# A change to a kernel

A Trainium2 kernel in raw Bass for eight cores. Each change is traced through the code before it is run; then its result is given, and at the end why.

## The inputs

The reference program's inputs, by name, type and shape, before any split over the cores:

~~~text
x: float32 [1, 16, 2048, 2048]
L0_conv_w: float32 [1, 16, 16]
L0_conv_qw1: float32 [1, 2048, 1, 2, 16]
L0_conv_qw2: float32 [1, 2048, 1, 2, 16]
L0_conv_kw1: float32 [1, 2048, 1, 2, 16]
L0_conv_kw2: float32 [1, 2048, 1, 2, 16]
L0_conv_qdd: float32 [1, 2048, 1, 16]
L0_conv_kdd: float32 [1, 2048, 1, 16]
L1_conv_qw1: float32 [1, 2048, 1, 2, 16]
L1_conv_qw2: float32 [1, 2048, 1, 2, 16]
L1_conv_kw1: float32 [1, 2048, 1, 2, 16]
L1_conv_kw2: float32 [1, 2048, 1, 2, 16]
L1_conv_qdd: float32 [1, 2048, 1, 16]
L1_conv_kdd: float32 [1, 2048, 1, 16]
L1_conv_w: float32 [1, 16, 16]
~~~

## The kernel

This version passes the check below. Lines that stand in the diff are not repeated here, as marked.

~~~python
from contextlib import ExitStack
import concourse.bass as bass
from concourse import mybir
ALU = mybir.AluOpType
ACT = mybir.ActivationFunctionType
AX = mybir.AxisListType
F32 = mybir.dt.float32
P = 128
LAYERS = 2
RANK = 2
CORES = 8
TB = 128
SB = 2
MATS = TB
BATCHES = TB // MATS
PIECES = 1
SIDE = 128
PAIRS = SIDE // SB
GROUP = 8
# ... lines 20 to 27 stand in the diff
PARTS = 2
PHASES = (("k", 0), ("q", 0), ("q", 1), ("k", 1))
def build(nc, x, base, q_factors, k_factors, out):
    STRIPS, HALVES = x.shape[:2]
    M = base.shape[2]
# ... lines 33 to 161 stand in the diff
            second = factor[:, :, FIRSTS:].rearrange("p r (f n) -> p r f n", f=RANK)
            eng.wait_ge(factors_loaded[b][i % DEPTH], (i // DEPTH + 1) * 16)
            if i:
                eng.wait_ge(built[b], i)
            eng.tensor_tensor(diag, same_m[:, :].rearrange("p (o n) -> p o n", o=1).broadcast_to([P, count, M]),
                              of_diag, ALU.mult).then_inc(multiplied_out[b], 1)
            eng.tensor_tensor(second, second, first, ALU.mult).then_inc(multiplied_out[b], 1)
            if kind == "q":
                eng.wait_ge(base_ready, 1)
                eng.wait_ge(multiplied_out[b], i * 2 + 1)
# ... lines 172 to 185 stand in the diff
            if kind == "k":
                return buf[:, b * GROUP_PAIRS:(b + 1) * GROUP_PAIRS, :, :]
            return buf[:, :, b * GROUP:(b + 1) * GROUP, :]
        def products(p, b):
            v = prod[:, b % SLOTS, :, :]
            if PHASES[p][0] == "k":
                return v.rearrange("p (a w) t -> p a t w", w=SB)
# ... lines 193 to 258 stand in the diff
        def _(pool):
            pool.memset(ident[:, :], 0.0).then_inc(ident_zero, 1)
            pool.wait_ge(ident_zero, 1)
# ... lines 262 to 363 stand in the diff
    from concourse.bass_utils import run_bass_kernel_spmd
    _, M, T, S = inputs["x"].shape
    E = P // M
    HALVES = T // E // TB
    STRIPS = S // CORES // SB
    arrays = [{} for _ in range(CORES)]
    nc = bacc.Bacc("TRN2", target_bir_lowering=False, num_devices=1)
    def dram(name, every):
        for core, a in enumerate(every):
            arrays[core][name] = a
        return nc.dram_tensor(name, every[0].shape, F32, kind="ExternalInput").ap()
    def layers(part):
        return np.stack([np.asarray(inputs[f"L{l}_conv_{part}"]) for l in range(LAYERS)]).squeeze()
    def own(a):
        return [np.ascontiguousarray(c) for c in a]
    xs = np.asarray(inputs["x"]).reshape(M, E, HALVES, BATCHES, MATS, CORES, STRIPS, SB)
    x = dram("x_tiles", own(xs.transpose(5, 6, 2, 3, 0, 1, 4, 7).reshape(CORES, STRIPS, HALVES, BATCHES, P, MATS, SB)))
    base = dram("base", [np.repeat(layers("w"), E, axis=1)] * CORES)
    def factors(kind):
        first = np.concatenate([layers(kind + "w1"), layers(kind + "dd")[:, :, None]], axis=2)
        second = layers(kind + "w2")
        first = first.transpose(3, 0, 1, 2)
        second = np.broadcast_to(second.reshape(1, *second.shape[:2], RANK * M), (*first.shape[:3], RANK * M))
        return np.concatenate([first, second], axis=3)
    q = factors("q").reshape(M, LAYERS, E, HALVES, PIECES, -1).transpose(1, 3, 4, 0, 2, 5)
    q_factors = dram("q_factors", [np.ascontiguousarray(q).reshape(LAYERS, HALVES, PIECES, P, -1)] * CORES)
    k = factors("k").reshape(M, LAYERS, CORES, STRIPS, PIECES, -1).transpose(2, 1, 3, 4, 0, 5)
    k_factors = dram("k_factors", own(np.repeat(k, E, axis=4)))
    out = nc.dram_tensor("out_tiles", x.shape, F32, kind="ExternalOutput").ap()
    build(nc, x, base, q_factors, k_factors, out)
    r = run_bass_kernel_spmd(nc, arrays, core_ids=list(range(CORES)))
    ys = np.stack([r.results[c]["out_tiles"] for c in range(CORES)])
    ys = ys.reshape(CORES, STRIPS, HALVES, BATCHES, M, E, MATS, SB).transpose(4, 5, 2, 3, 6, 0, 1, 7)
    return np.ascontiguousarray(ys).reshape(1, M, T, S)
~~~

## The check

Each version is built for the chip and then run in the instruction-level simulator with its race detector on. The run must end, and the outputs must be finite and agree with the reference within bounds. A version can fail by a data race, a semaphore race, a deadlock, NaN or inf, wrong values, a read of memory that it has not written, or a refusal by the build. The simulator fills memory that was never written with NaN and refuses most reads of bytes that still belong to an earlier tile.

## Change 1, to the kernel above

~~~diff
--- before.py
+++ after.py
@@ -20,8 +20,11 @@
 GROUPS = SIDE // GROUP
 GROUP_PAIRS = GROUP // SB
 SLOTS = 4
-ROUNDS = GROUPS // SLOTS
-PIECE = 2 * GROUP
+ROUND = GROUP * SLOTS
+ROUNDS = SIDE // ROUND
+RINGS = 2
+STAGES = 8
+AHEAD = STAGES - RINGS
 FIRSTS = RANK + 1
 DEPTH = 3
 WARMUPS = 9
@@ -33,129 +36,78 @@
     FACTORS = FIRSTS + RANK * M
     E = P // M
     BLOCKS = STRIPS // PAIRS
-    CL = BLOCKS * SIDE
     TILES = [(h, bl) for h in range(HALVES) for bl in range(BLOCKS)]
+    STEPS = [(tile, p, r) for tile in range(len(TILES)) for p in range(len(PHASES)) for r in range(ROUNDS)]
     assert x.shape[2] == 1 and TB == SIDE
-    def pieces(kind, layer, which):
-        return [(kind, layer, which, range(n, n + PIECE)) for n in range(0, SIDE, PIECE)]
-    k00, k01, k10, k11 = (pieces("k", l, bl) for l in range(LAYERS) for bl in range(BLOCKS))
-    q00, q10 = pieces("q", 0, 0), pieces("q", 1, 0)
-    k00[:1] = [("k", 0, 0, range(GROUP)), ("k", 0, 0, range(GROUP, PIECE))]
-    dve_builds = {"start": k00[:1]}
-    pool_builds = {"start": k00[1:2]}
-    def at(builds, tile, phase, *by_round):
-        for r, some in enumerate(by_round):
-            builds[tile, phase, r] = list(some)
-    at(dve_builds, 0, 0, [k00[2], k00[3], k00[4], k00[5], k00[6]], [], [q00[1], q00[2], k00[7], k00[8]], [q00[3], q00[4]])
-    at(pool_builds, 0, 0, [], [q00[0]], [], [])
-    at(dve_builds, 0, 1, [q00[5]], [q00[7]], [q10[0], k10[0]], [k10[1]])
-    at(pool_builds, 0, 1, [q00[6]], [], [q10[1], q10[2], q10[3]], [k10[2]])
-    at(dve_builds, 0, 2, [q10[4]], [q10[6], k10[3], k10[4]], [q10[7], k10[6], k10[7]], [k01[0], k01[1]])
-    at(pool_builds, 0, 2, [q10[5]], [k10[5]], [], [])
-    at(dve_builds, 0, 3, [k01[2]], [k01[3]], [k01[5]], [k01[6]])
-    at(pool_builds, 0, 3, [], [k01[4]], [], [k01[7]])
-    for bl in range(1, BLOCKS):
-        for p in (1, 2):
-            at(pool_builds, bl, p, *([piece] for piece in pieces("k", 1, bl)[(p - 1) * ROUNDS:p * ROUNDS]))
-    for h in range(1, HALVES):
-        q0, q1 = pieces("q", 0, h), pieces("q", 1, h)
-        at(dve_builds, h * BLOCKS - 1, 2, q0[:2], q0[2:4], q0[4:6], q0[6:])
-        at(dve_builds, h * BLOCKS, 1, q1[:1], q1[1:2], q1[2:3], q1[3:4])
-        at(dve_builds, h * BLOCKS, 2, q1[4:6], q1[6:])
-    other_spreaders = {
-        (0, 0, 0): ("dve", "pool", "dve", "act"),
-        (0, 0, 1): ("pool", "pool", "pool", "act"),
-        (0, 1, 2): ("act", "act", "act", "act"),
-        (0, 2, 0): ("pool", "act", "act", "act"),
-    }
-    def in_order(builds):
-        return [p for k in sorted(builds, key=lambda k: (-1,) if k == "start" else k) for p in builds[k]]
-    dve_order, pool_order = in_order(dve_builds), in_order(pool_builds)
-    def built_in(tile):
-        keys = [(tile, p, r) for p in range(len(PHASES)) for r in range(ROUNDS)]
-        return [piece for k in keys for builds in (dve_builds, pool_builds) for piece in builds.get(k, ())]
+    def table_of(step):
+        tile, p, r = STEPS[step]
+        kind, layer = PHASES[p]
+        return kind, layer, TILES[tile][kind == "k"], r
+    first_step = {}
+    for step in range(len(STEPS)):
+        first_step.setdefault(table_of(step), step)
+    fresh = [step for step in range(len(STEPS)) if first_step[table_of(step)] == step]
+    again = [step for step in range(len(STEPS)) if step not in fresh]
+    whole, early, late = range(ROUND), range(ROUND // 2), range(ROUND // 2, ROUND)
+    dve_steps = (1, 3)
+    items = {"dve": [(0, early)] + [(step, whole) for step in dve_steps]}
+    items["pool"] = [(0, late)] + [(step, whole) for step in fresh if step and step not in dve_steps]
     with ExitStack() as ctx:
         def sb(name, shape):
             return ctx.enter_context(nc.sbuf_tensor(name, shape, F32))
         def sem(name):
             return ctx.enter_context(nc.semaphore(name))
         tiles_sb = [sb(f"tile{h}", [P, PAIRS, SIDE, SB]) for h in range(2)]
-        q_table = sb("q_table", [P, LAYERS, SIDE, M])
-        k_table = sb("k_table", [P, LAYERS, CL, M])
-        ring = sb("ring", [P, SLOTS, GROUP, P])
+        ring = sb("ring", [P, RINGS, ROUND, M, E])
+        table = sb("table", [P, STAGES, ROUND, M])
         ident = sb("ident", [P, P])
         same_e = sb("same_e", [P, E])
         same_m = sb("same_m", [P, M])
         base_sb = sb("base_sb", [P, LAYERS, M])
-        factors = {b: sb(f"{b}_factors", [P, DEPTH, PIECE, FACTORS]) for b in ("dve", "pool")}
-        diags = {b: sb(f"{b}_diag", [P, PIECE, M]) for b in ("dve", "pool")}
+        factors = {b: sb(f"{b}_factors", [P, DEPTH, ROUND, FACTORS]) for b in items}
+        diags = {b: sb(f"{b}_diag", [P, ROUND, M]) for b in items}
+        tables = nc.dram_tensor("tables", [len(fresh), P, ROUND, M], F32).ap()
         prod = ctx.enter_context(nc.psum_tensor("prod", [P, SLOTS, GROUP, P], F32))
         base_loaded = sem("base_loaded")
         x_loaded = [sem(f"x_loaded{c}") for c in range(GROUPS)]
         stored = [sem(f"stored{c}") for c in range(GROUPS)]
-        factors_loaded = {b: [sem(f"{b}_factors_loaded{i}") for i in range(DEPTH)] for b in ("dve", "pool")}
+        factors_loaded = {b: [sem(f"{b}_factors_loaded{i}") for i in range(DEPTH)] for b in items}
         ident_zero = sem("ident_zero")
         ident_ready = sem("ident_ready")
         masks_ready = sem("masks_ready")
         base_ready = sem("base_ready")
         warmed = sem("warmed")
-        multiplied_out = {b: sem(f"{b}_multiplied_out") for b in ("dve", "pool")}
-        summed = {b: sem(f"{b}_summed") for b in ("dve", "pool")}
-        built = {b: sem(f"{b}_built") for b in ("dve", "pool")}
-        filled = [sem(f"filled{s}") for s in range(SLOTS)]
+        multiplied_out = {b: sem(f"{b}_multiplied_out") for b in items}
+        summed = {b: sem(f"{b}_summed") for b in items}
+        built = {b: sem(f"{b}_built") for b in items}
+        saved = [sem(f"saved{i}") for i in range(STAGES)]
+        reloaded = [sem(f"reloaded{i}") for i in range(STAGES)]
+        filled = [sem(f"filled{i}") for i in range(RINGS)]
         multiplied = sem("multiplied")
         act_evac = sem("act_evac")
         dve_evac = sem("dve_evac")
         part_multiplied = sem("part_multiplied")
         part_added = sem("part_added")
-        def batch(tile, p, b):
+        def group(tile, p, b):
             return (tile * len(PHASES) + p) * GROUPS + b
         def evacuated(tile, p, b):
             return (act_evac, dve_evac)[p % 2], (tile * 2 + p // 2) * GROUPS + b + 1
-        def fills(tile, p, r):
-            return (tile * len(PHASES) + p) * ROUNDS + r + 1
-        def piece_of(tile, p, r, s):
-            kind, layer = PHASES[p]
-            which = TILES[tile][kind == "k"]
-            first = (r * SLOTS + s) * GROUP
-            return next(x for x in dve_order + pool_order if x[:3] == (kind, layer, which) and first in x[3])
-        def piece_built(piece):
-            b, order = ("dve", dve_order) if piece in dve_order else ("pool", pool_order)
-            return built[b], order.index(piece) + 1
-        def entries(kind, layer, which, those):
-            first = those.start + (which * SIDE if kind == "k" else 0)
-            return (q_table if kind == "q" else k_table)[:, layer, first:first + len(those), :]
-        def spreader(tile, p, r, s):
-            if (tile, p, r) == (0, 0, 0):
-                return ("dve", "dve", "pool", "act")[s]
-            if (tile, p, r) in other_spreaders:
-                return other_spreaders[tile, p, r][s]
-            if s < 2:
-                return "pool"
-            return "dve" if s == 2 and (r == 0 or p % 2 == 0) else "act"
-        def ready_to_spread(eng, tile, p, r, s):
-            g = batch(tile, p, r * SLOTS + s)
-            eng.wait_ge(*piece_built(piece_of(tile, p, r, s)))
-            if g >= SLOTS:
-                eng.wait_ge(multiplied, g - SLOTS + 1)
-        def to_spread(tile, p, r, s):
-            first = (r * SLOTS + s) * GROUP
-            src = entries(*piece_of(tile, p, r, s)[:3], range(first, first + GROUP))
-            return src, ring[:, s, :, :].rearrange("p j (n e) -> p j n e", e=E)
-        def spread(eng, tile, p, r, s):
-            shape = [P, GROUP, M, E]
-            ready_to_spread(eng, tile, p, r, s)
-            src, dst = to_spread(tile, p, r, s)
-            eng.tensor_tensor(dst, src.rearrange("p j (n o) -> p j n o", o=1).broadcast_to(shape),
-                              same_e[:, :].rearrange("p (a b e) -> p a b e", a=1, b=1).broadcast_to(shape),
-                              ALU.mult).then_inc(filled[s], 1)
-        def slots_of(name, tile, p, r):
-            return [s for s in range(SLOTS) if spreader(tile, p, r, s) == name]
-        def make(eng, b, order, piece):
-            kind, layer, which, those = piece
-            i, count = order.index(piece), len(those)
-            sums = sum(2 if o[0] == "q" else 1 for o in order[:i])
-            table, diag = entries(*piece), diags[b][:, :count, :]
+        def filled_by(step, those=whole):
+            n = step // RINGS + 1 + (2 if step % RINGS == 0 else 0)
+            return filled[step % RINGS], 2 if those == early else n
+        def built_by(step, those):
+            b = "dve" if (step, those) in items["dve"] else "pool"
+            return built[b], items[b].index((step, those)) + 1
+        def slot_count(some, step):
+            return sum(s % STAGES == step % STAGES and s <= step for s in some)
+        def saved_by(step):
+            return saved[step % STAGES], slot_count(fresh, step) * 16
+        def make(eng, b, i):
+            step, those = items[b][i]
+            kind, layer = table_of(step)[:2]
+            count = len(those)
+            sums = sum(2 if table_of(o)[0] == "q" else 1 for o, _ in items[b][:i])
+            entries, diag = table[:, step % STAGES, those.start:those.stop, :], diags[b][:, :count, :]
             factor = factors[b][:, i % DEPTH, :count, :]
             first = factor[:, :, :RANK].rearrange("p r (f o) -> p r f o", o=1).broadcast_to([P, count, RANK, M])
             of_diag = factor[:, :, RANK:FIRSTS].broadcast_to([P, count, M])
@@ -172,14 +124,25 @@
                 eng.tensor_tensor(diag, diag, base_sb[:, layer, :].rearrange("p (o n) -> p o n", o=1).broadcast_to(
                     [P, count, M]), ALU.add).then_inc(summed[b], 1)
                 sums += 1
-                if which:
-                    tile = which * BLOCKS - 1
-                    for s in range(SLOTS):
-                        eng.wait_ge(filled[s], fills(tile, PHASES.index((kind, layer)), (those.stop - 1) // (SLOTS * GROUP)))
+            if step >= STAGES:
+                eng.wait_ge(*filled_by(step - STAGES))
+                if step - STAGES in fresh:
+                    eng.wait_ge(*saved_by(step - STAGES))
             eng.wait_ge(multiplied_out[b], i * 2 + 2)
-            eng.tensor_tensor(table, second[:, :, 0, :], second[:, :, 1, :], ALU.add).then_inc(summed[b], 1)
+            eng.tensor_tensor(entries, second[:, :, 0, :], second[:, :, 1, :], ALU.add).then_inc(summed[b], 1)
             eng.wait_ge(summed[b], sums + 1)
-            eng.tensor_tensor(table, table, diag, ALU.add).then_inc(built[b], 1)
+            eng.tensor_tensor(entries, entries, diag, ALU.add).then_inc(built[b], 1)
+        def ready_to_spread(eng, step, those):
+            if step >= RINGS:
+                tile, p, r = STEPS[step - RINGS]
+                eng.wait_ge(multiplied, group(tile, p, r * SLOTS + SLOTS - 1) + 1)
+            if step in fresh:
+                eng.wait_ge(*built_by(step, those))
+            else:
+                eng.wait_ge(reloaded[step % STAGES], slot_count(again, step) * 16)
+        def to_spread(step, those, e):
+            return (ring[:, step % RINGS, those.start:those.stop, :, e],
+                    table[:, step % STAGES, those.start:those.stop, :])
         def tile_of(tile, p, b):
             kind, layer = PHASES[p]
             buf = tiles_sb[(tile + 1 - layer) % 2]
@@ -193,66 +156,89 @@
             return v.rearrange("p t (a w) -> p a t w", w=SB)
         part_pairs = GROUP_PAIRS // PARTS
         def in_parts(tile, p, b):
-            return batch(tile, p, b) >= batch(len(TILES), 0, 0) - SLOTS
+            return group(tile, p, b) >= group(len(TILES), 0, 0) - SLOTS
         def parts_of(b):
             first = (b - (GROUPS - SLOTS)) * PARTS + 1
             return [(first + i, slice(i * part_pairs, (i + 1) * part_pairs)) for i in range(PARTS)]
         block = ctx.enter_context(nc.Block())
         @block.sync
         def _(sp):
-            loads = {"dve": 0, "pool": 0}
             def strips(of, tile, those):
                 h, bl = TILES[tile]
                 first = bl * PAIRS
                 return of[first + those.start:first + those.stop, h, 0, :, :, :].rearrange("a p t w -> p a t w")
             def load_x(tile, c):
-                sp.dma_start(tiles_sb[tile % 2][:, c * GROUP_PAIRS:(c + 1) * GROUP_PAIRS, :, :],
-                             strips(x, tile, slice(c * GROUP_PAIRS, (c + 1) * GROUP_PAIRS))
-                             ).then_inc(x_loaded[c], 16)
-            def load_factors(b, piece):
-                kind, layer, which, those = piece
-                i, count = loads[b], len(those)
-                assert (dve_order, pool_order)[b == "pool"][i] == piece
-                loads[b] += 1
+                those = slice(c * GROUP_PAIRS, (c + 1) * GROUP_PAIRS)
+                sp.dma_start(tiles_sb[tile % 2][:, those, :, :], strips(x, tile, those)).then_inc(x_loaded[c], 16)
+            def store(tile, c):
+                first = c * GROUP_PAIRS
+                if not in_parts(tile, 3, c):
+                    sp.wait_ge(*evacuated(tile, 3, c))
+                    sp.dma_start(strips(out, tile, slice(first, first + GROUP_PAIRS)), tile_of(tile, 3, c)
+                                 ).then_inc(stored[c], 16)
+                    return
+                for n, part in parts_of(c):
+                    sp.wait_ge(part_added, n)
+                    sp.dma_start(strips(out, tile, slice(first + part.start, first + part.stop)),
+                                 tile_of(tile, 3, c)[:, part, :, :]).then_inc(stored[c], 16)
+            def load_factors(b, i):
+                step, those = items[b][i]
+                kind, layer, which, r = table_of(step)
                 if i >= DEPTH:
                     sp.wait_ge(built[b], i - DEPTH + 1)
-                dst = factors[b][:, i % DEPTH, :count, :].rearrange("p r f -> p (r f)")
+                dst = factors[b][:, i % DEPTH, :len(those), :].rearrange("p r f -> p (r f)")
+                first = r * ROUND + those.start
                 if kind == "q":
-                    src = q_factors[layer, which, 0][:, those.start * FACTORS:those.stop * FACTORS]
+                    src = q_factors[layer, which, 0][:, first * FACTORS:(first + len(those)) * FACTORS]
                 else:
-                    first = (which * SIDE + those.start) // SB
-                    src = k_factors[layer, first:first + count // SB, 0, :, :].rearrange("a p f -> p a f")
+                    first = (which * SIDE + first) // SB
+                    src = k_factors[layer, first:first + len(those) // SB, 0, :, :].rearrange("a p f -> p a f")
                     dst = dst.rearrange("p (a f) -> p a f", f=SB * FACTORS)
                 sp.dma_start(dst, src).then_inc(factors_loaded[b][i % DEPTH], 16)
-            def load(*what):
-                for v in what:
-                    if isinstance(v, int):
-                        load_x(0, v)
-                    else:
-                        load_factors("dve" if v in dve_order else "pool", v)
-            load(k00[0], k00[1], 0, k00[2], k00[3], 1, 2, 3, 4, k00[4], 5, k00[5], k00[6])
+            def save(step):
+                for those in (early, late) if step == 0 else (whole,):
+                    sp.wait_ge(*built_by(step, those))
+                sp.dma_start(tables[fresh.index(step)], table[:, step % STAGES, :, :]
+                             ).then_inc(saved[step % STAGES], 16)
+            def reload(step):
+                sp.wait_ge(*filled_by(step - STAGES))
+                if step - STAGES in fresh:
+                    sp.wait_ge(*saved_by(step - STAGES))
+                origin = first_step[table_of(step)]
+                sp.wait_ge(*saved_by(origin))
+                sp.dma_start(table[:, step % STAGES, :, :], tables[fresh.index(origin)]
+                             ).then_inc(reloaded[step % STAGES], 16)
+            load_factors("dve", 0)
+            load_factors("pool", 0)
+            load_x(0, 0)
+            load_factors("dve", 1)
+            load_x(0, 1)
+            load_factors("pool", 1)
+            load_x(0, 2)
             sp.dma_start(base_sb[:, :, :], base.rearrange("l p n -> p l n")).then_inc(base_loaded, 16)
-            load(q00[0], 6, 7, q00[1], q00[2], 8, 9, 10, k00[7], k00[8], 11, 12, 13, q00[3], 14, 15, q00[4],
-                 q00[5], q00[6], q00[7], q10[0], k10[0], q10[1], q10[2], q10[3], k10[1], k10[2], q10[4],
-                 q10[5], q10[6], k10[3], k10[4], k10[5], q10[7], k10[6], k10[7], k01[0], k01[1], k01[2],
-                 k01[3], k01[4], k01[5], k01[6], k01[7])
-            for tile in range(len(TILES)):
-                for c in range(GROUPS):
-                    if tile + 1 < len(TILES):
-                        sp.wait_ge(multiplied, batch(tile, 3, c) + 1)
-                        load_x(tile + 1, c)
-                    if not in_parts(tile, 3, c):
-                        sp.wait_ge(*evacuated(tile, 3, c))
-                        sp.dma_start(strips(out, tile, slice(c * GROUP_PAIRS, (c + 1) * GROUP_PAIRS)),
-                                     tile_of(tile, 3, c)).then_inc(stored[c], 16)
-                        continue
-                    for n, part in parts_of(c):
-                        sp.wait_ge(part_added, n)
-                        first = c * GROUP_PAIRS
-                        sp.dma_start(strips(out, tile, slice(first + part.start, first + part.stop)),
-                                     tile_of(tile, 3, c)[:, part, :, :]).then_inc(stored[c], 16)
-                for piece in built_in(tile + 1):
-                    load(piece)
+            load_x(0, 3)
+            load_factors("dve", 2)
+            load_x(0, 4)
+            load_factors("pool", 2)
+            for c in range(5, 9):
+                load_x(0, c)
+            load_factors("pool", 3)
+            for c in range(9, GROUPS):
+                load_x(0, c)
+            for step, (tile, p, r) in enumerate(STEPS):
+                if step in fresh:
+                    save(step)
+                later = step + AHEAD
+                if later in again:
+                    reload(later)
+                elif (later, whole) in items["pool"] and items["pool"].index((later, whole)) > DEPTH:
+                    load_factors("pool", items["pool"].index((later, whole)))
+                if p == 3:
+                    for c in range(r * SLOTS, (r + 1) * SLOTS):
+                        if tile + 1 < len(TILES):
+                            sp.wait_ge(multiplied, group(tile, p, c) + 1)
+                            load_x(tile + 1, c)
+                        store(tile, c)
             for c in range(GROUPS):
                 sp.wait_ge(stored[c], (len(TILES) + (PARTS - 1) * in_parts(len(TILES) - 1, 3, c)) * 16)
         @block.gpsimd
@@ -262,102 +248,103 @@
             pool.affine_select(out=ident[:, :], in_=ident[:, :], compare_op=ALU.not_equal, fill=1.0,
                                base=0, pattern=[[-1, P]], channel_multiplier=1).then_inc(ident_ready, 1)
             pool.wait_ge(masks_ready, 2)
-            def builds(key):
-                for piece in pool_builds.get(key, ()):
-                    make(pool, "pool", pool_order, piece)
-            builds("start")
-            for tile in range(len(TILES)):
-                for p in range(len(PHASES)):
-                    for r in range(ROUNDS):
-                        for s in slots_of("pool", tile, p, r):
-                            spread(pool, tile, p, r, s)
-                        builds((tile, p, r))
+            for i in range(len(items["pool"])):
+                make(pool, "pool", i)
         @block.vector
         def _(dve):
+            def spread(step, those, es):
+                ready_to_spread(dve, step, those)
+                for e in es:
+                    dst, src = to_spread(step, those, e)
+                    last = dve.tensor_scalar(dst, src, same_e[:, e:e + 1], None, ALU.mult)
+                last.then_inc(filled[step % RINGS], 1)
+            def evacuate(tile, p, b):
+                there = tile_of(tile, p, b)
+                if in_parts(tile, p, b):
+                    for n, part in parts_of(b):
+                        dve.wait_ge(part_multiplied, n)
+                        dve.tensor_tensor(there[:, part, :, :], products(p, b)[:, part, :, :], there[:, part, :, :],
+                                          ALU.add).then_inc(part_added, 1)
+                    return
+                dve.wait_ge(multiplied, group(tile, p, b) + 1)
+                dve.tensor_tensor(there, products(p, b), there, ALU.add).then_inc(dve_evac, 1)
             dve.wait_ge(ident_ready, 1)
             dve.tensor_reduce(same_m[:, :], ident[:, :].rearrange("p (m e) -> p m e", e=E), AX.X, ALU.add
                               ).then_inc(masks_ready, 1)
             dve.tensor_reduce(same_e[:, :], ident[:, :].rearrange("p (m e) -> p e m", e=E), AX.X, ALU.add
                               ).then_inc(masks_ready, 1)
             dve.wait_ge(masks_ready, 2)
-            def builds(key):
-                for piece in dve_builds.get(key, ()):
-                    make(dve, "dve", dve_order, piece)
-            def evacuate(tile, p, b):
-                there = tile_of(tile, p, b)
-                if in_parts(tile, p, b):
-                    for n, part in parts_of(b):
-                        dve.wait_ge(part_multiplied, n)
-                        dve.tensor_tensor(there[:, part, :, :], products(p, b)[:, part, :, :], there[:, part, :, :], ALU.add
-                                          ).then_inc(part_added, 1)
-                    return
-                dve.wait_ge(multiplied, batch(tile, p, b) + 1)
-                dve.tensor_tensor(there, products(p, b), there, ALU.add).then_inc(dve_evac, 1)
-            builds("start")
-            for tile in range(len(TILES)):
-                for p in range(0, len(PHASES), 2):
-                    for r in range(ROUNDS):
-                        for s in slots_of("dve", tile, p, r):
-                            spread(dve, tile, p, r, s)
-                        builds((tile, p, r))
-                        if (tile, p, r) == (0, 0, 0):
-                            dve.wait_ge(base_loaded, 16)
-                            dve.tensor_tensor(base_sb[:, :, :], base_sb[:, :, :],
-                                              same_m[:, :].rearrange("p (o n) -> p o n", o=1).broadcast_to([P, LAYERS, M]),
-                                              ALU.add).then_inc(base_ready, 1)
-                    for s in slots_of("dve", tile, p + 1, 0):
-                        spread(dve, tile, p + 1, 0, s)
-                    dve.wait_ge(*evacuated(tile, p, GROUPS - 1))
-                    for r in range(ROUNDS):
-                        builds((tile, p + 1, r))
-                        for s in range(SLOTS):
-                            evacuate(tile, p + 1, r * SLOTS + s)
+            make(dve, "dve", 0)
+            spread(0, early, range(E // 2))
+            for step, (tile, p, r) in enumerate(STEPS):
+                if step + 1 in dve_steps:
+                    make(dve, "dve", dve_steps.index(step + 1) + 1)
+                if p % 2 == 0:
+                    spread(step + 1, whole, range(E))
+                if step == 0:
+                    dve.wait_ge(base_loaded, 16)
+                    dve.tensor_tensor(base_sb[:, :, :], base_sb[:, :, :],
+                                      same_m[:, :].rearrange("p (o n) -> p o n", o=1).broadcast_to([P, LAYERS, M]),
+                                      ALU.add).then_inc(base_ready, 1)
+                if p % 2:
+                    if r == 0:
+                        dve.wait_ge(*evacuated(tile, p - 1, GROUPS - 1))
+                    for s in range(SLOTS):
+                        evacuate(tile, p, r * SLOTS + s)
         @block.scalar
         def _(act):
+            def spread(step, those, es):
+                ready_to_spread(act, step, those)
+                for e in es:
+                    dst, src = to_spread(step, those, e)
+                    last = act.activation(dst, src, ACT.Copy, scale=same_e[:, e:e + 1])
+                last.then_inc(filled[step % RINGS], 1)
             def evacuate(tile, p, b):
                 if p == 0 and tile:
                     act.wait_ge(stored[b], tile * 16)
-                act.wait_ge(multiplied, batch(tile, p, b) + 1)
+                act.wait_ge(multiplied, group(tile, p, b) + 1)
                 act.activation(tile_of(tile, p, b), products(p, b), ACT.Copy).then_inc(act_evac, 1)
             act.wait_ge(masks_ready, 2)
-            act.activation(ring[:, SLOTS - 1, 0, :1], same_e[:, :1], ACT.Copy).then_inc(warmed, 1)
+            act.activation(ring[:, 1, 0, :1, 0], same_e[:, :1], ACT.Copy).then_inc(warmed, 1)
             act.wait_ge(warmed, 1)
-            for tile in range(len(TILES)):
-                for p in range(len(PHASES)):
-                    for r in range(ROUNDS):
-                        for s in slots_of("act", tile, p, r):
-                            ready_to_spread(act, tile, p, r, s)
-                            src, dst = to_spread(tile, p, r, s)
-                            for e in range(E):
-                                last = act.activation(dst[:, :, :, e], src, ACT.Copy, scale=same_e[:, e:e + 1])
-                            last.then_inc(filled[s], 1)
-                        if p % 2 == 0:
-                            for s in range(SLOTS):
-                                evacuate(tile, p, r * SLOTS + s)
+            spread(0, early, range(E // 2, E))
+            spread(0, late, range(E))
+            for step, (tile, p, r) in enumerate(STEPS):
+                if p % 2 == 0:
+                    for s in range(SLOTS):
+                        evacuate(tile, p, r * SLOTS + s)
+                elif step + 1 < len(STEPS):
+                    spread(step + 1, whole, range(E))
         @block.tensor
         def _(pe):
             pe.wait_ge(ident_ready, 1)
             for j in range(WARMUPS):
                 pe.matmul(prod[:, SLOTS - 1, j % GROUP, :], ident[:, :], ident[:, :], start=True, stop=True)
-            for tile in range(len(TILES)):
-                for p, (kind, layer) in enumerate(PHASES):
-                    src = tiles_sb[(tile + layer) % 2]
-                    for b in range(GROUPS):
-                        s, g = b % SLOTS, batch(tile, p, b)
-                        pe.wait_ge(filled[s], fills(tile, p, b // SLOTS))
-                        if g >= SLOTS:
-                            pe.wait_ge(*evacuated(*divmod((g - SLOTS) // GROUPS, len(PHASES)), (g - SLOTS) % GROUPS))
-                        if p == 0:
-                            pe.wait_ge(x_loaded[b], tile * 16 + 16)
-                        if p == 2:
-                            pe.wait_ge(*evacuated(tile, 1, b))
-                        for j in range(b * GROUP, (b + 1) * GROUP):
-                            cols = src[:, j // SB, :, j % SB] if kind == "k" else src[:, :, j, :]
-                            last = pe.matmul(prod[:, s, j % GROUP, :], ring[:, s, j % GROUP, :], cols, start=True, stop=True)
-                            if in_parts(tile, p, b) and (j + 1) % (part_pairs * SB) == 0:
-                                last.then_inc(part_multiplied, 1)
-                        if not in_parts(tile, p, b):
-                            last.then_inc(multiplied, 1)
+            for step, (tile, p, r) in enumerate(STEPS):
+                kind, layer = PHASES[p]
+                src = tiles_sb[(tile + layer) % 2]
+                for s in range(SLOTS):
+                    b = r * SLOTS + s
+                    g = group(tile, p, b)
+                    if step == 0 and s == 0:
+                        pe.wait_ge(*filled_by(0, early))
+                    elif s == 0 or (step == 0 and s * GROUP == late.start):
+                        pe.wait_ge(*filled_by(step))
+                    if g >= SLOTS:
+                        pe.wait_ge(*evacuated(*divmod((g - SLOTS) // GROUPS, len(PHASES)), (g - SLOTS) % GROUPS))
+                    if p == 0:
+                        pe.wait_ge(x_loaded[b], tile * 16 + 16)
+                    if p == 2:
+                        pe.wait_ge(*evacuated(tile, 1, b))
+                    for j in range(GROUP):
+                        at = b * GROUP + j
+                        cols = src[:, at // SB, :, at % SB] if kind == "k" else src[:, :, at, :]
+                        last = pe.matmul(prod[:, s, j, :], ring[:, step % RINGS, s * GROUP + j, :, :].rearrange(
+                            "p n e -> p (n e)"), cols, start=True, stop=True)
+                        if in_parts(tile, p, b) and (j + 1) % (part_pairs * SB) == 0:
+                            last.then_inc(part_multiplied, 1)
+                    if not in_parts(tile, p, b):
+                        last.then_inc(multiplied, 1)
 def kernel(**inputs):
     import numpy as np
     import concourse.bacc as bacc
~~~

### Trace

**Step 1. Hunks in order.**
- Constants: ROUND = 32, ROUNDS = 4, RINGS = 2, STAGES = 8, AHEAD = 6. PIECE goes.
- Schedule: piece lists are replaced by `STEPS`, `fresh`, `again`, `items`.
- Buffers: q_table and k_table go. `ring` is [P,2,32,M,E] and `table` is [P,8,32,M]. Factors and diags widen to 32, and a DRAM `tables` appears.
- Semaphores: `saved` and `reloaded` (8 each) are new, and `filled` is cut to 2.
- make: new slot waits, and `entries` lies in `table`.
- sync: save, reload, and a changed load order.
- gpsimd: makes only.
- vector and scalar: spread by `e`, plus the ACT warm-up write, now to `ring[:, 1, 0, :1, 0]`.
- tensor: walks steps and waits on `filled_by`.

**Step 2. Space.** The old unpack of four piece lists over LAYERS x BLOCKS gives BLOCKS = 2. M = 16, E = 8 is the largest power of two for which the old sizes fit. The new bytes per partition are tiles 131072, ring 32768, table 16384, factors 2·3·32·35·4 = 26880, diags 4096, ident 512, same_e 32, same_m 64 and base 128. They sum to 211936. The Trainium skill gives about 208 KiB usable, which is 212992. The old sum was 212832, so the new one fits.

**Step 3. Fresh and again.** HALVES = T // E // TB = 2, giving four tiles and 64 steps. Fresh steps are 0-19, 28-31 and 36-43. The pool items are (0, late), 2, 4..19, 28..31, 36..43, which makes 30. DVE holds (0, early), 1 and 3. Range equality makes `index` and `in` work, so `built_by(0, late)` is pool 1 and `built_by(3, whole)` is dve 3.

**Step 4. Can SP and the pool block each other?**
- SP preloads pool items 0-3; item 3 waits for built[pool] >= 1.
- SP step 0 saves step 0, then loads item 4 after built >= 2. SP step 12 loads item 16 (step 18) after built >= 14, which is step 15. That step needs filled_by(7) and saved_by(7), both reachable before step 12 is stored.
- SP step 14 reloads step 20. It needs filled_by(12), which DVE spreads at its step 11 after PE finishes step 10.
- SP step 33 loads item 25 after built >= 23, which is step 36. That needs filled_by(28) and saved_by(28).
- SP step 38 reloads step 44, needing filled_by(36) and saved_by(36), issued at SP step 36.

No cycle appears.

**Step 5. Table slot reuse.** Pool's make of step 8 overwrites slot 0 only after `eng.wait_ge(*filled_by(step - STAGES))` and the saved wait. filled_by(0) = 3 covers both halves. Reload carries the same two waits. For step 28 the previous user is step 20, an again step, and its spread waited for `reloaded`. The DRAM read follows `saved_by(origin)` with full multiples of 16, as the Trainium skill's DMA page asks. This closes.

**Step 6. Tiles and PSUM.** PE keeps its `evacuated` wait for g >= 4. The next x load follows `multiplied`, and act's p = 0 evacuation waits for `stored[b]`. DVE waits for `evacuated(tile, p - 1, GROUPS - 1)` at r = 0 of each odd phase. One group covers 8·128·4 = 4096 bytes, two whole banks, so slots share no bank.

**Step 7. Spread hand-over.** DVE spreads 1-4, act 5-8, DVE 9-12. Each step n waits for `multiplied` of step n-2, so for n >= 2 the ring half is free and increments of one `filled` are ordered through PE. Act's spread(8) at its step 7 needs PE through step 6, which DVE evacuations permit. Steps 0 and 1 carry no such wait and need their own look.

**Step 8. Step 0's count.** filled[0] receives DVE early +1, act early +1 and act late +1. PE's first wait is `filled_by(0, early)`, value 2. Could two other increments meet it? Act early needs built[dve] >= 1, and act late needs built[pool] >= 1. Neither waits for DVE's `spread(0, early, range(E // 2))`. If DVE is late, act's two increments reach 2 while e = 0..3 of the early half are unwritten. Nothing in the pool's item 0 depends on that spread. The wait is ambiguous, and this is a possible semaphore race. The value 3 at s = 2 is sound, since it needs all three.

**Step 9. Step 1's ring half.** Act runs `act.activation(ring[:, 1, 0, :1, 0], same_e[:, :1], ACT.Copy).then_inc(warmed, 1)`. It writes ring index 1, entry 0, n = 0, e = 0. DVE at loop step 0 runs `spread(step + 1, whole, range(E))`. Its e = 0 destination is `ring[:, 1, 0:32, :, 0]`, which contains the same word in every partition. Does anything place act's write before it?
- `ready_to_spread(dve, 1, whole)`: `step >= RINGS` is false, so there is no multiplied wait. It waits only for built[dve] >= 2.
- Earlier DVE waits are ident_ready (pool), masks_ready (DVE), factors_loaded[dve] and DVE's own multiplied_out, summed and built.
- SP issues dve factors 0 and 1 with no wait, so no act edge passes through it.
- `warmed` is waited for only by act.

The old write went to slot SLOTS - 1 = 3, whose round 0 spreader in the old table was "act", so `act.wait_ge(warmed, 1)` sufficed. Here slot 1's first spreader is DVE. The two engines write one SBUF word with no ordering path, a write-write race whatever the timing. If act's write landed last, it would leave same_e[:, 0] in the stationary operand.

**Step 10. Remaining operands.** `tensor_scalar` reads a [P,1] fp32 scalar from SBUF, and act takes the same column as scale. Both are legal. Both destinations [P,32,M] step E elements within a partition. The matmul view `p n e -> p (n e)` is contiguous, 128 columns. Every e is covered: 0-3 by DVE and 4-7 by act for step 0 early, all 8 by act for late.

Lines 172-185 of the evacuation and view code are partly unprinted, and nothing above rests on them.

**Step 11. Weighing.** Slot reuse, reload order, progress and space hold. Two faults remain. The filled[0] >= 2 ambiguity depends on which increments arrive. The warm-up write against DVE's spread of step 1 is unordered on every schedule, and both accesses run near the start. The certain one ranks first: the forecast is that the race detector reports a data race on `ring`, with the semaphore race as the main alternative.

Verdict before the run: it fails with a data race (chance of passing: 6 in 100).

### Result

The version failed with a semaphore race.

~~~text
SemaphoreRace: Activation (I-1534) increments semaphore 166:filled0 from 2 to 3 and is not ordered after PE (I-2162)'s wait for it >= 2, which can be met by DVE (I-906) (incremented it to 1) and also by this update: on hardware the wait may pass after either.
~~~

## Trying a fix

Step 8 found this: Activation's 2 to 3 is act's late half, PE's wait is `filled_by(0, early)`, and DVE's 1 belongs to the early half. Act's late increment must follow both early ones. Step 9's warm-up write is mended too, in a word that act spreads first.

~~~diff
--- before.py
+++ after.py
@@ -306,7 +306,8 @@
                 act.activation(tile_of(tile, p, b), products(p, b), ACT.Copy).then_inc(act_evac, 1)
             act.wait_ge(masks_ready, 2)
-            act.activation(ring[:, 1, 0, :1, 0], same_e[:, :1], ACT.Copy).then_inc(warmed, 1)
+            act.activation(ring[:, 0, ROUND - 1, :1, 0], same_e[:, :1], ACT.Copy).then_inc(warmed, 1)
             act.wait_ge(warmed, 1)
             spread(0, early, range(E // 2, E))
+            act.wait_ge(*filled_by(0, early))
             spread(0, late, range(E))
             for step, (tile, p, r) in enumerate(STEPS):
~~~

Before the late half only the two early increments can reach `filled[0]`, so act's new wait for 2 sees both and its third increment follows them. DVE's early half waits for nothing of act's, so no deadlock arises. The warm-up word lies in the late half, which act overwrites and DVE reaches again only after `multiplied`. Counts and space stay unchanged. The remaining risk is a further fault in the save and reload chain, hidden so far. Chance of passing: 86 in 100.

The patched version passed the check.

The run confirms both edits together, not on a chip; neither was tested alone, and no run reported the warm-up race. The patch cures the race with more order than needed: act's late half can no longer overlap DVE's early one. A separate count for DVE's early half would avoid that. So "must follow both early ones" is too strong: following PE's wait, or leaving that semaphore, would also do.

## Why change 1 failed

The rule comes from the message and the settled ordering rule: an increment that a wait did not count, but that can also meet it in place of a counted one, must be ordered after the wait or after the increments that it counted. The older kernel gave each `filled[s]` one fill per round, and the next fill waited for `multiplied`. A chip could be harmed too: by the code, PE may multiply with e = 0 to 3 of the early entries unwritten.

The trace in hindsight. Step 8 found the reported fault but called it only possible, and step 11 said that it "depends on which increments arrive" and ranked it below step 9's write. That was the slip. The ambiguity is structural: neither act's late spread nor DVE's early one waits for PE or for the other, so the detector can object even when the counts arrive harmlessly. DVE's step 1 spread also comes only after its step 0 increment and a whole `make(dve, "dve", dve_steps.index(step + 1) + 1)`, so the semaphore race was plausibly the first report. The printed code does not fix the checker's order with certainty.

Step 9's second fault, the warm-up write to `ring[:, 1, 0, :1, 0]`, has no ordering path in the printed code; that rests on the code alone.

The note after step 10 was wrong that lines 172-185 are partly unprinted, since the listing says they stand in the diff. The byte totals of step 2, recounted, hold.

To carry over. When a change makes several engines increment one semaphore, list every increment that can reach each waited value; a wait below the full total is a race when an increment that it did not count can also meet it in place of a counted one and is ordered neither after the wait nor after the increments that it counted. Such a race does not depend on the order in which the counts happen to arrive, so it ranks with a certain data race.
